# A change to a kernel

A Trainium2 kernel in raw Bass. Each change is traced through the code before it is run; then its result is given, and at the end why.

## The inputs

From the reference program:

~~~python
kernel_name = 'mk_seq_postln_d1_jaxref_r8_5ef821'
~~~

The reference program's inputs, by name, type and shape:

~~~text
L0_attn_x: float32 [4, 256, 256]
L0_attn_wq: float32 [256, 256]
L0_attn_wk: float32 [32, 256]
L0_attn_wv: float32 [32, 256]
L0_attn_wo: float32 [256, 256]
L0_attn_bq: float32 [256]
L0_attn_bk: float32 [32]
L0_attn_bv: float32 [32]
L0_ffn_router_w: float32 [8, 256]
L0_ffn_gate_up_proj: float32 [8, 256, 1024]
L0_ffn_down_proj: float32 [8, 512, 256]
L0_ffn_shared_gate_w: float32 [256, 512]
L0_ffn_shared_up_w: float32 [256, 512]
L0_ffn_shared_down_w: float32 [512, 256]
~~~

## The kernel

This version passes the check below. Parts that the changes do not touch are left out, as marked.

~~~python
import numpy as np
import concourse.bass as bass
from concourse import mybir
from contextlib import ExitStack
FP32 = mybir.dt.float32
FP32R = mybir.dt.float32r
BF16 = mybir.dt.bfloat16
U32 = mybir.dt.uint32
I32 = mybir.dt.int32
ALU = mybir.AluOpType
ACT = mybir.ActivationFunctionType
AX = mybir.AxisListType
P = 128
B, L, E = 4, 256, 256
T = B * L
NT = T // P
KE = E // P
HQ, HKV, D = 16, 2, 16
HALF = D // 2
HR = HQ + HKV
NQKV = (HQ + 2 * HKV) * D
NX, F = 8, 512
KF = F // P
TT = L // P
PAIRS = HQ // 2
NP = B * PAIRS
NG = NP // 2
GB = HQ // 4
CAP = 256
NSLOT = NX * CAP
THETA = 10000.0
EPS = 1e-5
MASKED = -1.0e30
WSET = KE * 2 * F + KF * E
NSETS = 1 + NX
SHARED_BLOCKS = T // CAP
NB = SHARED_BLOCKS + NX
RAW = 3
RING = 3
EARLY = 2
QUARTER = WSET // 4
def misc_uses():
    slots = [[] for _ in range(NP + 1)]
# ... lines 44 to 55 left out
            slots[at + 6] += [("wo", b - 1, 0)]
    first = [("proj", 0, 0), ("proj", 0, 1)] + [("qT", 0, i) for i in range(4)] + [("kT", 0, 0)]
    slots[NP] = [("otr", B - 1, 0), ("otr", B - 1, 1), ("onT", B - 1, 0), ("wo", B - 1, 0)]
    order = first + [u for s in slots for u in s]
    return first, slots, {u: i for i, u in enumerate(order)}
def set_of(block):
    return 0 if block < SHARED_BLOCKS else block - SHARED_BLOCKS + 1
def last_block(s):
    return SHARED_BLOCKS - 1 + s
def part_of(part):
    return slice(0, KE * 2 * F) if part == 0 else slice(KE * 2 * F, WSET)
def quarter(q, half=None):
    if half is None:
        return slice(q * QUARTER, (q + 1) * QUARTER)
    return slice(q * QUARTER + half * QUARTER // 2, q * QUARTER + (half + 1) * QUARTER // 2)
def split_steps():
    steps = {}
    for s in range(EARLY, NSETS):
        free = 0 if s < RING else last_block(s - RING) + 1
        for q in range(4):
            steps.setdefault(divmod(free * KF + 1 + q, KF), []).append((s, q))
    return steps
def raw_loaded(s):
    return 16 * sum(3 if r == 0 else 2 for r in range(s % RAW, s + 1, RAW))
def split_count(s, q):
    return 4 * (s - EARLY) + q + 1
def program(nc, x, xT, wqkvT, bqkv, woT, rwT, wgu, wd, swg, swu, swd, cosq, sinq, cf, cb, out):
    first_uses, slot_uses, use_at = misc_uses()
    split_at = split_steps()
    xs_dram = nc.dram_tensor("xs_dram", (NSLOT, E), FP32).ap()
    ys_dram = nc.dram_tensor("ys_dram", (NSLOT, E), FP32).ap()
    ctx = ExitStack()
    with ctx:
        def sb(name, shape, dt=FP32):
            return ctx.enter_context(nc.sbuf_tensor(name, shape, dt))
        def sem(name):
            return ctx.enter_context(nc.semaphore(name))
# ... lines 93 to 100 left out
        r1 = sb("r1", [P, NT, E])
        rw_s = sb("rw_s", [P, KE, NX])
        rw_r = sb("rw_r", [P, KE, 2, NX], FP32R)
        stats = sb("stats", [P, NT, 6])
        mv = sb("mv", [P, NT, 2])
# ... lines 106 to 113 left out
        score = sb("score", [P, NT])
# ... lines 115 to 128 left out
        def early(name, shape, dt=FP32):
            return attention.enter_context(nc.sbuf_tensor(name, shape, dt))
# ... lines 131 to 150 left out
        oT_s = early("oT_s", [P, GB, L])
        on = early("on", [P, TT, HQ, D])
        onT_s = early("onT_s", [P, TT, KE, P])
        attention.close()
        x1T_h = sb("x1T_h", [P, KE, T], FP32R)
        x1T_l = sb("x1T_l", [P, KE, T], FP32R)
        x1s = sb("x1s", [P, 2, E])
        w_h += [sb(f"w_h{i}", [P, WSET], FP32R) for i in range(EARLY, RING)]
        w_l += [sb(f"w_l{i}", [P, WSET], FP32R) for i in range(EARLY, RING)]
        xs = sb("xs", [P, 2, TT, E])
        ys = sb("ys", [P, 2, TT, E])
        xsT_h = sb("xsT_h", [P, 2, KE, CAP], FP32R)
        xsT_l = sb("xsT_l", [P, 2, KE, CAP], FP32R)
# ... lines 164 to 167 left out
        y_sh = sb("y_sh", [P, NT, E])
        back = sb("back", [P, NT, E])
        bank = [ctx.enter_context(nc.psum_tensor(f"bank{i}", [P, 512], FP32)) for i in range(8)]
        SCORES, PT, OT, MISC = [0, 2], [4, 5], 6, 7
# ... lines 172 to 176 left out
        raw_in = [sem(f"raw_in{i}") for i in range(RAW)]
# ... lines 178 to 190 left out
        x1T_full, x1T_high, x1T_low = sem("x1T_full"), sem("x1T_high"), sem("x1T_low")
        rw_ready = sem("rw_ready")
        logits_full, onehot_ready, rank_full = sem("logits_full"), sem("onehot_ready"), sem("rank_full")
        top_ready, score_ready, slot_ready = sem("top_ready"), sem("score_ready"), sem("slot_ready")
        scaled, zeroed = sem("scaled"), sem("zeroed")
        zero_rows = sem("zero_rows")
        scattered = [sem("scattered0"), sem("scattered1")]
        w_high, w_low_dve, w_low_pool = sem("w_high"), sem("w_low_dve"), sem("w_low_pool")
        early_high, early_low = sem("early_high"), sem("early_low")
        xs_in = [sem("xs_in0"), sem("xs_in1")]
        xsT_full, xsT_high, xsT_low = sem("xsT_full"), sem("xsT_high"), sem("xsT_low")
        gu_full, gate_ready, h_ready, h_high, h_low = (
            sem("gu_full"), sem("gate_ready"), sem("h_ready"), sem("h_high"), sem("h_low"))
        y_full, y_sh_ready, ys_ready = sem("y_full"), sem("y_sh_ready"), sem("ys_ready")
        ys_out = [sem("ys_out0"), sem("ys_out1")]
        got = [sem(f"got{t}") for t in range(NT)]
        var2, std2, done = sem("var2"), sem("std2"), sem("done")
        stored = sem("stored")
        over_ready, over_full, n_over_ready = sem("over_ready"), sem("over_full"), sem("n_over_ready")
        back_zero = sem("back_zero")
        o_w, o_rows, o_xT_full, o_xT, o_gu, o_gate, o_h, o_y, o_sum = (
            sem("o_weights"), sem("o_rows"), sem("o_xT_full"), sem("o_xT"), sem("o_gate_up"),
            sem("o_gate"), sem("o_h"), sem("o_y"), sem("o_sum"))
        block = ctx.enter_context(nc.Block())
        def gu(par, high, f, k, up):
            w = (w_h if high else w_l)[par][:, 0:KE * 2 * F].rearrange("p (k n) -> p k n", k=KE)
            return w[:, k, up * F + f * P:up * F + (f + 1) * P]
        def down(par, high, f):
            w = (w_h if high else w_l)[par][:, KE * 2 * F:].rearrange("p (f n) -> p f n", f=KF)
            return w[:, f, :]
        def overflow(eng):
            eng.wait_ge(n_over_ready, 1)
            return eng.If(eng.value_load(n_over[0:1, 0:1], min_val=0, max_val=T) > 0)
        @block.sync
        def _(sp):
# ... lines 226 to 229 left out
            sp.dma_start(wo_s[:, :, :], woT.rearrange("(k p) n -> p k n", p=P)).then_inc(ld_w, 16)
            sp.dma_start(r1[:, :, :], x.rearrange("(t p) e -> p t e", p=P)).then_inc(ld_r, 16)
            sp.dma_start(rw_s[:, :, :], rwT.rearrange("(k p) n -> p k n", p=P)).then_inc(ld_r, 16)
            sp.wait_ge(zeroed, 1)
# ... lines 234 to 237 left out
            def load_set(s):
                if s >= RAW:
                    if s - RAW < EARLY:
                        sp.wait_ge(early_low, 4 * (s - RAW) + 4)
                    else:
                        sp.wait_ge(w_low_dve, split_count(s - RAW, 3))
                        sp.wait_ge(w_low_pool, split_count(s - RAW, 3))
                r = w_raw[:, s % RAW, :]
                g, d = r[:, 0:KE * 2 * F].rearrange("p (k n) -> p k n", k=KE), r[:, KE * 2 * F:]
                if s == 0:
                    sp.dma_start(g[:, :, 0:F], swg.rearrange("(k p) n -> p k n", p=P)).then_inc(raw_in[0], 16)
                    sp.dma_start(g[:, :, F:], swu.rearrange("(k p) n -> p k n", p=P)).then_inc(raw_in[0], 16)
                    src = swd
                else:
                    sp.dma_start(g, wgu[s - 1].rearrange("(k p) n -> p k n", p=P)).then_inc(raw_in[s % RAW], 16)
                    src = wd[s - 1]
                sp.dma_start(d.rearrange("p (f n) -> p f n", f=KF),
                             src.rearrange("(f p) n -> p f n", p=P)).then_inc(raw_in[s % RAW], 16)
            for s in range(RAW):
                load_set(s)
            for s in range(RAW, 4):
                load_set(s)
            for n in range(SHARED_BLOCKS, NB):
                e = n - SHARED_BLOCKS
                if e == 0:
                    sp.wait_ge(scattered[0], 16 * (NT // 2))
                    sp.wait_ge(scattered[1], 16 * (NT // 2))
                if e >= 2:
                    sp.wait_ge(xsT_full, e - 1)
                sp.dma_start(xs[:, e % 2, :, :],
                             xs_dram[e * CAP:(e + 1) * CAP, :].rearrange("(t p) d -> p t d", p=P)
                             ).then_inc(xs_in[e % 2], 16)
                if e + 4 < NSETS:
                    load_set(e + 4)
                if e >= 1:
                    sp.wait_ge(ys_ready, e)
                    sp.dma_start(ys_dram[(e - 1) * CAP:e * CAP, :].rearrange("(t p) d -> p t d", p=P),
                                 ys[:, (e - 1) % 2, :, :]).then_inc(ys_out[(e - 1) % 2], 16)
            sp.wait_ge(ys_ready, NX)
            sp.dma_start(ys_dram[(NX - 1) * CAP:, :].rearrange("(t p) d -> p t d", p=P),
                         ys[:, (NX - 1) % 2, :, :]).then_inc(ys_out[(NX - 1) % 2], 16)
            with overflow(sp):
                with sp.Fori(0, NX) as e:
                    sp.wait_ge(o_sum, e * SHARED_BLOCKS + 1)
                    g, d = w_raw[:, 0, part_of(0)], w_raw[:, 0, part_of(1)]
                    sp.dma_start(g.rearrange("p (k n) -> p k n", k=KE),
                                 wgu[bass.ds(e, 1)].rearrange("a (k p) n -> p (a k) n", p=P)).then_inc(o_w, 16)
                    sp.dma_start(d.rearrange("p (f n) -> p f n", f=KF),
                                 wd[bass.ds(e, 1)].rearrange("a (f p) n -> p (a f) n", p=P)).then_inc(o_w, 16)
            for t in range(NT):
                sp.wait_ge(done, t + 1)
                sp.dma_start(out[t * P:(t + 1) * P, :], back[:, t, :]).then_inc(stored, 16)
            sp.wait_ge(stored, 16 * NT)
        @block.gpsimd
        def _(pool):
# ... lines 293 to 297 left out
            def split_early(s, q):
                c = quarter(q)
                pool.wait_ge(raw_in[s], raw_loaded(s))
                pool.tensor_scalar(w_h[s][:, c], w_raw[:, s, c], 1.0, None, ALU.mult).then_inc(early_high, 1)
                pool.wait_ge(early_high, 4 * s + q + 1)
                pool.tensor_tensor(w_l[s][:, c], w_raw[:, s, c], w_h[s][:, c].bitcast(FP32),
                                   ALU.subtract).then_inc(early_low, 1)
            early_quarters = [(s, q) for s in range(EARLY) for q in range(4)]
            for b in range(B):
                for t in range(TT):
# ... lines 308 to 312 left out
                    pool.tensor_tensor(rot_s[:, t, :, 0, :], qk[:, :, 1, :], sin_s[:, t, :, 0, :],
                                       ALU.mult).then_inc(rope_sin, 1)
                    pool.tensor_tensor(rot_s[:, t, :, 1, :], qk[:, :, 0, :], sin_s[:, t, :, 1, :],
                                       ALU.mult).then_inc(rope_sin, 1)
                    if b >= 2:
                        pool.wait_ge(pv_done, GB * (b - 1))
# ... lines 319 to 324 left out
            def split_low(s, q):
                pool.wait_ge(w_high, split_count(s, q))
                c = quarter(q, 1)
                pool.tensor_tensor(w_l[s % RING][:, c], w_raw[:, s % RAW, c],
                                   w_h[s % RING][:, c].bitcast(FP32), ALU.subtract).then_inc(w_low_pool, 1)
            pool.wait_ge(slot_ready, 1)
            pool.wait_ge(zero_rows, 16 * NX * TT)
            for t in range(NT):
                pool.wait_ge(scaled, t + 1)
                pool.indirect_dma_start(xs_dram, bass.IndirectOffsetOnAxis(ap=slot_u[:, t:t + 1], axis=0),
                                        x1s[:, t % 2, :], None, bounds_check=NSLOT - 1,
                                        oob_is_err=False).then_inc(scattered[t % 2], 16)
            pool.wait_ge(x1T_full, 1)
            pool.memset(back[:, :, :], 0.0).then_inc(back_zero, 1)
            for s in range(EARLY, NSETS):
                for q in range(4):
                    split_low(s, q)
            pool.wait_ge(back_zero, 1)
            pool.wait_ge(ys_out[0], 16 * (NX // 2))
            pool.wait_ge(ys_out[1], 16 * (NX // 2))
            for t in range(NT):
                pool.indirect_dma_start(back[:, t, :], None, ys_dram,
                                        bass.IndirectOffsetOnAxis(ap=slot_u[:, t:t + 1], axis=0),
                                        bounds_check=NSLOT - 1, oob_is_err=False).then_inc(got[t], 16)
        @block.scalar
        def _(act):
# ... lines 351 to 356 left out
            def high_parts(b, t):
                i = b * TT + t
                act.wait_ge(rope_sum, i + 1)
                if b:
                    act.wait_ge(misc_full, use_at[("kT", b - 1, 0)] + 1)
                act.activation(q4[:, t, :, 0:2, :], rot[:, t, 0:HQ, :].unsqueeze(2).broadcast_to((P, HQ, 2, D)),
                               ACT.Copy).then_inc(q_high, 1)
                act.activation(k4[:, t, :, :, 0, :], rot[:, t, HQ:, :].unsqueeze(2).broadcast_to((P, HKV, 4, D)),
                               ACT.Copy).then_inc(q_high, 1)
            def exps(p):
                b, u = divmod(p, PAIRS)
                act.wait_ge(max_ready, 2 * p + 2)
                if p >= 2:
                    act.wait_ge(pt_full, 2 * (p - 1))
                s = SCORES[p % 2]
                for j in range(2):
                    h = 2 * u + j
                    for t, src, dst in ((1, bank[s][:, j * L:(j + 1) * L], probs[:, p % 2, j, 0:L]),
                                        (0, bank[s + 1][:, j * P:(j + 1) * P], probs[:, p % 2, j, L:L + P])):
                        act.activation(dst, src, ACT.Exp, bias=negmax[:, b, t, h:h + 1],
                                       accum_out=denom[:, b, t, h:h + 1]).then_inc(exp_ready, 1)
# ... lines 378 to 401 left out
            def o_evac(g):
                act.wait_ge(pv_done, g + 1)
                if g >= GB:
                    act.wait_ge(misc_full, use_at[("otr", g // GB - 1, 1)] + 1)
                act.activation(oT_s[:, g % GB, :], bank[OT][:, 0:L], ACT.Copy).then_inc(o_ev, 1)
# ... lines 407 to 429 left out
            def split_high(s, q):
                act.wait_ge(raw_in[s % RAW], raw_loaded(s))
                if s >= RING:
                    act.wait_ge(y_full, last_block(s - RING) + 1)
                c = quarter(q)
                act.activation(w_h[s % RING][:, c], w_raw[:, s % RAW, c], ACT.Copy).then_inc(w_high, 1)
            act.wait_ge(var_ready, 1)
            act.activation(std[:, :], mv[:, :, 1], ACT.Sqrt).then_inc(std_ready, 1)
            for c in range(NT // 2):
                act.wait_ge(x1T_full, c + 1)
# ... lines 440 to 442 left out
            act.wait_ge(top_ready, 1)
            act.activation(score[:, :], top[:, :], ACT.Sigmoid).then_inc(score_ready, 1)
            def silu(n, f):
                i = n * KF + f
                act.wait_ge(gu_full, i + 1)
                if i >= 2:
                    act.wait_ge(h_ready, i - 1)
                act.activation(gate[:, i % 2, :], bank[4 + i % 4][:, 0:CAP], ACT.Silu).then_inc(gate_ready, 1)
            def h_split(n, f):
                i = n * KF + f
                act.wait_ge(h_ready, i + 1)
                if n >= 2:
                    act.wait_ge(y_full, n - 1)
                act.activation(hT_h[:, n % 2, f, :], hT[:, i % 2, :], ACT.Copy).then_inc(h_high, 1)
            def xs_high(e):
                act.wait_ge(xsT_full, e + 1)
                if e >= 2:
                    act.wait_ge(gu_full, (SHARED_BLOCKS + e - 1) * KF)
                act.activation(xsT_h[:, e % 2, :, :], bank[2 + e % 2][:, :].rearrange("p (k q) -> p k q", k=KE),
                               ACT.Copy).then_inc(xsT_high, 1)
            def ys_copy(e):
                n = SHARED_BLOCKS + e
                act.wait_ge(y_full, n + 1)
                if e >= 2:
                    act.wait_ge(ys_out[e % 2], 16 * (e // 2))
                act.activation(ys[:, e % 2, :, :].rearrange("p t d -> p (t d)"), bank[n % 2][:, :],
                               ACT.Copy).then_inc(ys_ready, 1)
            for n in range(NB):
                for f in range(KF):
                    silu(n, f)
                    if f:
                        h_split(n, f - 1)
                    if f == 1 and n > SHARED_BLOCKS:
                        e = n - 1 - SHARED_BLOCKS
                        ys_copy(e)
                    if f == 3 and n + 1 >= SHARED_BLOCKS and n + 1 < NB:
                        xs_high(n + 1 - SHARED_BLOCKS)
                    for s, q in split_at.get((n, f), []):
                        split_high(s, q)
                h_split(n, KF - 1)
            ys_copy(NX - 1)
            with overflow(act):
                with act.Fori(0, NX * SHARED_BLOCKS) as i:
                    for f in range(KF):
                        act.wait_ge(o_gu, i * KF + f + 1)
                        act.wait_ge(o_h, i * KF + f + 1)
                        act.activation(gate[:, 0, :], bank[4][:, 0:CAP], ACT.Silu).then_inc(o_gate, 1)
            act.wait_ge(var2, 1)
            act.activation(std[:, :], mv[:, :, 1], ACT.Sqrt).then_inc(std2, 1)
        @block.vector
        def _(dve):
            links = [0]
            def link(ins):
                links[0] += 1
                ins.then_inc(dve_link, 1)
                dve.wait_ge(dve_link, links[0])
            def low_parts(b, t):
                i = b * TT + t
                dve.wait_ge(q_high, 2 * i + 2)
                dve.tensor_tensor(q4[:, t, :, 2:4, :], rot[:, t, 0:HQ, :].unsqueeze(2).broadcast_to((P, HQ, 2, D)),
                                  q4[:, t, :, 0:2, :].bitcast(FP32), ALU.subtract).then_inc(q_low, 1)
                dve.tensor_tensor(k4[:, t, :, :, 1, :], rot[:, t, HQ:, :].unsqueeze(2).broadcast_to((P, HKV, 4, D)),
                                  k4[:, t, :, :, 0, :].bitcast(FP32), ALU.subtract).then_inc(q_low, 1)
# ... lines 506 to 558 left out
            def maxes(p):
                b, u = divmod(p, PAIRS)
                dve.wait_ge(scores_full, p + 1)
                s = SCORES[p % 2]
                dve.reduce_max(negmax[:, b, 1, 2 * u:2 * u + 2], bank[s][:, :].rearrange("p (h k) -> p h k", h=2),
                               AX.X, negate=True).then_inc(max_ready, 1)
                dve.reduce_max(negmax[:, b, 0, 2 * u:2 * u + 2],
                               bank[s + 1][:, 0:2 * P].rearrange("p (h k) -> p h k", h=2),
                               AX.X, negate=True).then_inc(max_ready, 1)
# ... lines 568 to 604 left out
            def split_low(s, q):
                dve.wait_ge(w_high, split_count(s, q))
                c = quarter(q, 0)
                dve.tensor_tensor(w_l[s % RING][:, c], w_raw[:, s % RAW, c],
                                  w_h[s % RING][:, c].bitcast(FP32), ALU.subtract).then_inc(w_low_dve, 1)
# ... lines 610 to 635 left out
            link(dve.reduce_sum(over[:, :], place[:, :, :], AX.X))
            link(dve.tensor_tensor(over[:, :], slot_f[:, :], over[:, :], ALU.is_ge))
            dve.tensor_copy(over_b[:, :], over[:, :]).then_inc(over_ready, 1)
            link(dve.scalar_tensor_tensor(out=slot_f[:, :], in0=over[:, :], scalar=float(NSLOT),
                                          in1=slot_f[:, :], op0=ALU.mult, op1=ALU.add))
            dve.tensor_copy(slot_u[:, :], slot_f[:, :]).then_inc(slot_ready, 1)
            dve.tensor_tensor(over_mask[:, :, :], onehot[:, :, :],
                              over[:, :].unsqueeze(2).broadcast_to((P, NT, NX)), ALU.mult)
            dve.wait_ge(over_full, 1)
            link(dve.reduce_sum(n_over_f[:, :], bank[3][:, NT * NX:NT * NX + NT], AX.X))
            dve.tensor_copy(n_over[:, :], n_over_f[:, :]).then_inc(n_over_ready, 1)
            dve.wait_ge(score_ready, 1)
            def scale_rows(t):
                if t >= 2:
                    dve.wait_ge(scattered[t % 2], 16 * (t // 2))
                dve.tensor_scalar(x1s[:, t % 2, :], r1[:, t, :], score[:, t:t + 1], None,
                                  ALU.mult).then_inc(scaled, 1)
            def h_product(n, f):
                i = n * KF + f
                dve.wait_ge(gate_ready, i + 1)
                if i >= 2:
                    dve.wait_ge(h_high, i - 1)
                    dve.wait_ge(h_low, i - 1)
                dve.tensor_tensor(hT[:, i % 2, :], bank[4 + i % 4][:, CAP:2 * CAP], gate[:, i % 2, :],
                                  ALU.mult).then_inc(h_ready, 1)
            def h_rest(n, f):
                i = n * KF + f
                dve.wait_ge(h_high, i + 1)
                dve.tensor_tensor(hT_l[:, n % 2, f, :], hT[:, i % 2, :], hT_h[:, n % 2, f, :].bitcast(FP32),
                                  ALU.subtract).then_inc(h_low, 1)
            def xs_low(e):
                dve.wait_ge(xsT_high, e + 1)
                dve.tensor_tensor(xsT_l[:, e % 2, :, :], bank[2 + e % 2][:, :].rearrange("p (k q) -> p k q", k=KE),
                                  xsT_h[:, e % 2, :, :].bitcast(FP32), ALU.subtract).then_inc(xsT_low, 1)
            rows = 0
            for n in range(NB):
                for f in range(KF):
                    h_product(n, f)
                    if f:
                        h_rest(n, f - 1)
                    if f == 1 and 1 <= n <= SHARED_BLOCKS:
                        dve.wait_ge(y_full, n)
                        dve.tensor_tensor(y_sh[:, (n - 1) * TT:n * TT, :],
                                          bank[(n - 1) % 2][:, :].rearrange("p (t e) -> p t e", t=TT),
                                          r1[:, (n - 1) * TT:n * TT, :], ALU.add).then_inc(y_sh_ready, 1)
                    if f == 3 and n + 1 >= SHARED_BLOCKS and n + 1 < NB:
                        xs_low(n + 1 - SHARED_BLOCKS)
                    if rows < NT:
                        scale_rows(rows)
                        rows += 1
                    for s, q in split_at.get((n, f), []):
                        split_low(s, q)
                h_rest(n, KF - 1)
            with overflow(dve):
                dve.sem_inc(o_h, 1)
                dve.sem_inc(o_sum, 1)
                with dve.Fori(0, NX) as e:
                    with dve.Fori(0, SHARED_BLOCKS) as c:
                        i = e * SHARED_BLOCKS + c
                        for t in range(TT):
                            dve.tensor_scalar(xs[:, 0, t, :],
                                              r1[:, bass.ds(c * TT + t, 1), :].rearrange("p a e -> p (a e)"),
                                              score[:, bass.ds(c * TT + t, 1)], None, ALU.mult
                                              ).then_inc(o_rows, 1)
                        dve.wait_ge(o_xT_full, i + 1)
                        dve.tensor_copy(xsT_o, bank[2][:, :].rearrange("p (k c) -> p k c", k=KE)
                                        ).then_inc(o_xT, 1)
                        for f in range(KF):
                            dve.wait_ge(o_gate, i * KF + f + 1)
                            dve.tensor_tensor(hT_o[:, f, :], bank[4][:, CAP:2 * CAP], gate[:, 0, :],
                                              ALU.mult).then_inc(o_h, 1)
                        dve.wait_ge(o_y, i + 1)
                        for t in range(TT):
                            rows = y_sh[:, bass.ds(c * TT + t, 1), :].rearrange("p a e -> p (a e)")
                            last = dve.scalar_tensor_tensor(
                                out=rows, in0=bank[0][:, t * E:(t + 1) * E],
                                scalar=over_mask[:, bass.ds(c * TT + t, 1), bass.ds(e, 1)].rearrange("p a b -> p (a b)"),
                                in1=rows, op0=ALU.mult, op1=ALU.add)
                        last.then_inc(o_sum, 1)
                        dve.wait_ge(o_sum, i + 2)
            for t in range(NT):
                dve.wait_ge(got[t], 16)
                link(dve.tensor_tensor(y_sh[:, t, :], y_sh[:, t, :], back[:, t, :], ALU.add))
                link(dve.bn_stats(stats[:, t, :], y_sh[:, t, :]))
                link(dve.bn_aggr(mv[:, t, :], stats[:, t, :]))
            dve.tensor_scalar(mv[:, :, 1], mv[:, :, 1], EPS, None, ALU.add).then_inc(var2, 1)
            dve.wait_ge(std2, 1)
            link(dve.reciprocal(rstd[:, :], std[:, :]))
            for t in range(NT):
                dve.tensor_scalar(back[:, t, :], y_sh[:, t, :], mv[:, t, 0:1], rstd[:, t:t + 1],
                                  ALU.subtract, ALU.mult).then_inc(done, 1)
        @block.tensor
        def _(pe):
            def scores(p):
# ... lines 730 to 744 left out
                pe.matmul(bank[s + 1][:, 0:2 * P].rearrange("p (h k) -> p h k", h=2), ident_b, mask2,
                          start=False, stop=True).then_inc(scores_full, 1)
            def transpose_probs(p, j):
                pe.wait_ge(exp_ready, 4 * p + 2 * j + 2)
                if p:
                    pe.wait_ge(pt_ev[j], p)
                pr = probs[:, p % 2, j, :]
                for dst, src in ((0, L), (P, 0), (2 * P, P)):
                    last = pe.transpose(bank[PT[j]][:, dst:dst + P], pr[:, src:src + P], ident)
                last.then_inc(pt_full, 1)
# ... lines 755 to 848 left out
                              start=(k == 0), stop=False)
                for k in range(KE):
                    last = pe.matmul(o[:, 0:NX], x1T_l[:, k, t * P:(t + 1) * P], rw_r[:, k, 0, :],
                                     start=False, stop=(k == KE - 1))
            last.then_inc(logits_full, 1)
            def products(n):
                if n < SHARED_BLOCKS:
                    c = slice(n * CAP, (n + 1) * CAP)
                    return [(x1T_h[:, k, c], x1T_l[:, k, c]) for k in range(KE)]
                e = n - SHARED_BLOCKS
                return [(xsT_h[:, e % 2, k, :], xsT_l[:, e % 2, k, :]) for k in range(KE)]
            def weights(s, q):
                if s < EARLY:
                    pe.wait_ge(early_low, 4 * s + q + 1)
                else:
                    pe.wait_ge(w_low_dve, split_count(s, q))
                    pe.wait_ge(w_low_pool, split_count(s, q))
            def gate_up(n, f):
                i = n * KF + f
                par = set_of(n) % RING
                if f == 0:
                    weights(set_of(n), 2)
                    if n >= SHARED_BLOCKS:
                        pe.wait_ge(xsT_low, n - SHARED_BLOCKS + 1)
                if i >= 4:
                    pe.wait_ge(h_ready, i - 3)
                xt = products(n)
                for up in range(2):
                    o = bank[4 + i % 4][:, up * CAP:(up + 1) * CAP]
                    for k in range(KE):
                        pe.matmul(o, gu(par, True, f, k, up), xt[k][0], start=(k == 0), stop=False)
                        pe.matmul(o, gu(par, True, f, k, up), xt[k][1], start=False, stop=False)
                        last = pe.matmul(o, gu(par, False, f, k, up), xt[k][0], start=False, stop=(k == KE - 1))
                last.then_inc(gu_full, 1)
            def down_rows(n):
                par = set_of(n) % RING
                pe.wait_ge(h_low, (n + 1) * KF)
                weights(set_of(n), 3)
                if n >= 2:
                    if n - 2 < SHARED_BLOCKS:
                        pe.wait_ge(y_sh_ready, n - 1)
                    else:
                        pe.wait_ge(ys_ready, n - 1 - SHARED_BLOCKS)
                for t in range(TT):
                    o = bank[n % 2][:, t * E:(t + 1) * E]
                    c = slice(t * P, (t + 1) * P)
                    for f in range(KF):
                        pe.matmul(o, hT_h[:, n % 2, f, c], down(par, True, f), start=(f == 0), stop=False)
                        pe.matmul(o, hT_h[:, n % 2, f, c], down(par, False, f), start=False, stop=False)
                        last = pe.matmul(o, hT_l[:, n % 2, f, c], down(par, True, f), start=False,
                                         stop=(f == KF - 1))
                last.then_inc(y_full, 1)
            def rows_T(e):
                pe.wait_ge(xs_in[e % 2], 16 * (e // 2 + 1))
                if e >= 2:
                    pe.wait_ge(xsT_low, e - 1)
                for k in range(KE):
                    for t in range(TT):
                        last = pe.transpose(bank[2 + e % 2][:, k * CAP + t * P:k * CAP + (t + 1) * P],
                                            xs[:, e % 2, t, k * P:(k + 1) * P], ident)
                last.then_inc(xsT_full, 1)
            for n in range(NB):
                for f in range(KF):
# ... lines 912 to 920 left out
                    if n == 0 and f == 1:
                        pe.wait_ge(over_ready, 1)
                        pe.matmul(bank[3][:, NT * NX:NT * NX + NT], ones_b, over_b[:, :], start=True,
                                  stop=True).then_inc(over_full, 1)
                    if f == 0 and n:
                        down_rows(n - 1)
                    if f == 2 and n + 1 >= SHARED_BLOCKS and n + 1 < NB:
                        rows_T(n + 1 - SHARED_BLOCKS)
            down_rows(NB - 1)
            with overflow(pe):
                with pe.Fori(0, NX) as e, pe.Fori(0, SHARED_BLOCKS) as c:
                    i = e * SHARED_BLOCKS + c
                    pe.wait_ge(o_rows, i * TT + TT)
                    for k in range(KE):
                        for t in range(TT):
                            last = pe.transpose(bank[2][:, k * CAP + t * P:k * CAP + (t + 1) * P],
                                                xs[:, 0, t, k * P:(k + 1) * P], ident)
                    last.then_inc(o_xT_full, 1)
                    pe.wait_ge(o_xT, i + 1)
                    pe.wait_ge(o_w, e * 32 + 32)
                    g, d = w_raw[:, 0, part_of(0)], w_raw[:, 0, part_of(1)]
                    g, d = g.rearrange("p (k n) -> p k n", k=KE), d.rearrange("p (f n) -> p f n", f=KF)
                    for f in range(KF):
                        pe.wait_ge(o_h, i * KF + f + 1)
                        for up in range(2):
                            for k in range(KE):
                                n = up * F + f * P
                                last = pe.matmul(bank[4][:, up * CAP:(up + 1) * CAP], g[:, k, n:n + P],
                                                 xsT_o[:, k, :], start=(k == 0), stop=(k == KE - 1))
                        last.then_inc(o_gu, 1)
                    pe.wait_ge(o_h, i * KF + KF + 1)
                    for t in range(TT):
                        for f in range(KF):
                            last = pe.matmul(bank[0][:, t * E:(t + 1) * E], hT_o[:, f, t * P:(t + 1) * P],
                                             d[:, f, :], start=(f == 0), stop=(f == KF - 1))
                    last.then_inc(o_y, 1)
def constants():
    half = np.arange(HALF, dtype=np.float32) / np.float32(HALF)
# ... lines 959 to 965 left out
    cf = np.concatenate([eye, np.tile(np.arange(NX, dtype=np.float32), (P, 1))], 1)
# ... lines 967 to 971 left out
def kernel(**inputs):
# ... lines 973 to 993 left out
    args = [nc.dram_tensor(n, v.shape, mybir.dt.from_np(v.dtype), kind="ExternalInput").ap()
            for n, v in arrays.items()]
    out = nc.dram_tensor("out", (T, E), FP32, kind="ExternalOutput").ap()
# ... lines 997 to 1000 left out
~~~

## The check

Each version is built for the chip and then run in the instruction-level simulator with its race detector on. The run must end, and the outputs must be finite and agree with the reference within bounds. A version can fail by a data race, a semaphore race, a deadlock, NaN or inf, wrong values, a read of memory that it has not written, or a refusal by the build. The simulator fills memory that was never written with NaN and refuses most reads of bytes that still belong to an earlier tile.

## Change 1, to the kernel above

~~~diff
--- before.py
+++ after.py
@@ -32,9 +32,11 @@
 EPS = 1e-5
 MASKED = -1.0e30
 WSET = KE * 2 * F + KF * E
-NSETS = 1 + NX
-SHARED_BLOCKS = T // CAP
-NB = SHARED_BLOCKS + NX
+NSETS = NX + 2
+CHUNKS = T // CAP
+SH1 = CHUNKS // 2
+NB = CHUNKS + NX
+SH2 = SH1 + NX
 RAW = 3
 RING = 3
 EARLY = 2
@@ -59,9 +61,11 @@
     order = first + [u for s in slots for u in s]
     return first, slots, {u: i for i, u in enumerate(order)}
 def set_of(block):
-    return 0 if block < SHARED_BLOCKS else block - SHARED_BLOCKS + 1
+    return min(max(block - SH1 + 1, 0), NSETS - 1)
+def chunk_of(block):
+    return block if block < SH1 else block - NX if block >= SH2 else None
 def last_block(s):
-    return SHARED_BLOCKS - 1 + s
+    return SH1 - 1 + s
 def part_of(part):
     return slice(0, KE * 2 * F) if part == 0 else slice(KE * 2 * F, WSET)
 def quarter(q, half=None):
@@ -76,7 +80,7 @@
             steps.setdefault(divmod(free * KF + 1 + q, KF), []).append((s, q))
     return steps
 def raw_loaded(s):
-    return 16 * sum(3 if r == 0 else 2 for r in range(s % RAW, s + 1, RAW))
+    return 16 * sum(3 if r in (0, NSETS - 1) else 2 for r in range(s % RAW, s + 1, RAW))
 def split_count(s, q):
     return 4 * (s - EARLY) + q + 1
 def program(nc, x, xT, wqkvT, bqkv, woT, rwT, wgu, wd, swg, swu, swd, cosq, sinq, cf, cb, out):
@@ -154,7 +158,7 @@
         attention.close()
         x1T_h = sb("x1T_h", [P, KE, T], FP32R)
         x1T_l = sb("x1T_l", [P, KE, T], FP32R)
-        x1s = sb("x1s", [P, 2, E])
+        x1s = sb("x1s", [P, NT, E])
         w_h += [sb(f"w_h{i}", [P, WSET], FP32R) for i in range(EARLY, RING)]
         w_l += [sb(f"w_l{i}", [P, WSET], FP32R) for i in range(EARLY, RING)]
         xs = sb("xs", [P, 2, TT, E])
@@ -194,7 +198,7 @@
         top_ready, score_ready, slot_ready = sem("top_ready"), sem("score_ready"), sem("slot_ready")
         scaled, zeroed = sem("scaled"), sem("zeroed")
         zero_rows = sem("zero_rows")
-        scattered = [sem("scattered0"), sem("scattered1")]
+        scattered = sem("scattered")
         w_high, w_low_dve, w_low_pool = sem("w_high"), sem("w_low_dve"), sem("w_low_pool")
         early_high, early_low = sem("early_high"), sem("early_low")
         xs_in = [sem("xs_in0"), sem("xs_in1")]
@@ -244,9 +248,9 @@
                         sp.wait_ge(w_low_pool, split_count(s - RAW, 3))
                 r = w_raw[:, s % RAW, :]
                 g, d = r[:, 0:KE * 2 * F].rearrange("p (k n) -> p k n", k=KE), r[:, KE * 2 * F:]
-                if s == 0:
-                    sp.dma_start(g[:, :, 0:F], swg.rearrange("(k p) n -> p k n", p=P)).then_inc(raw_in[0], 16)
-                    sp.dma_start(g[:, :, F:], swu.rearrange("(k p) n -> p k n", p=P)).then_inc(raw_in[0], 16)
+                if s in (0, NSETS - 1):
+                    sp.dma_start(g[:, :, 0:F], swg.rearrange("(k p) n -> p k n", p=P)).then_inc(raw_in[s % RAW], 16)
+                    sp.dma_start(g[:, :, F:], swu.rearrange("(k p) n -> p k n", p=P)).then_inc(raw_in[s % RAW], 16)
                     src = swd
                 else:
                     sp.dma_start(g, wgu[s - 1].rearrange("(k p) n -> p k n", p=P)).then_inc(raw_in[s % RAW], 16)
@@ -257,11 +261,12 @@
                 load_set(s)
             for s in range(RAW, 4):
                 load_set(s)
-            for n in range(SHARED_BLOCKS, NB):
-                e = n - SHARED_BLOCKS
-                if e == 0:
-                    sp.wait_ge(scattered[0], 16 * (NT // 2))
-                    sp.wait_ge(scattered[1], 16 * (NT // 2))
+            def store_rows(e):
+                sp.wait_ge(ys_ready, e + 1)
+                sp.dma_start(ys_dram[e * CAP:(e + 1) * CAP, :].rearrange("(t p) d -> p t d", p=P),
+                             ys[:, e % 2, :, :]).then_inc(ys_out[e % 2], 16)
+            sp.wait_ge(scattered, 16 * NT)
+            for e in range(NX):
                 if e >= 2:
                     sp.wait_ge(xsT_full, e - 1)
                 sp.dma_start(xs[:, e % 2, :, :],
@@ -269,16 +274,13 @@
                              ).then_inc(xs_in[e % 2], 16)
                 if e + 4 < NSETS:
                     load_set(e + 4)
-                if e >= 1:
-                    sp.wait_ge(ys_ready, e)
-                    sp.dma_start(ys_dram[(e - 1) * CAP:e * CAP, :].rearrange("(t p) d -> p t d", p=P),
-                                 ys[:, (e - 1) % 2, :, :]).then_inc(ys_out[(e - 1) % 2], 16)
-            sp.wait_ge(ys_ready, NX)
-            sp.dma_start(ys_dram[(NX - 1) * CAP:, :].rearrange("(t p) d -> p t d", p=P),
-                         ys[:, (NX - 1) % 2, :, :]).then_inc(ys_out[(NX - 1) % 2], 16)
+                if e >= 2:
+                    store_rows(e - 2)
+            store_rows(NX - 2)
+            store_rows(NX - 1)
             with overflow(sp):
                 with sp.Fori(0, NX) as e:
-                    sp.wait_ge(o_sum, e * SHARED_BLOCKS + 1)
+                    sp.wait_ge(o_sum, e * CHUNKS + 1)
                     g, d = w_raw[:, 0, part_of(0)], w_raw[:, 0, part_of(1)]
                     sp.dma_start(g.rearrange("p (k n) -> p k n", k=KE),
                                  wgu[bass.ds(e, 1)].rearrange("a (k p) n -> p (a k) n", p=P)).then_inc(o_w, 16)
@@ -332,8 +334,8 @@
             for t in range(NT):
                 pool.wait_ge(scaled, t + 1)
                 pool.indirect_dma_start(xs_dram, bass.IndirectOffsetOnAxis(ap=slot_u[:, t:t + 1], axis=0),
-                                        x1s[:, t % 2, :], None, bounds_check=NSLOT - 1,
-                                        oob_is_err=False).then_inc(scattered[t % 2], 16)
+                                        x1s[:, t, :], None, bounds_check=NSLOT - 1,
+                                        oob_is_err=False).then_inc(scattered, 16)
             pool.wait_ge(x1T_full, 1)
             pool.memset(back[:, :, :], 0.0).then_inc(back_zero, 1)
             for s in range(EARLY, NSETS):
@@ -457,11 +459,11 @@
             def xs_high(e):
                 act.wait_ge(xsT_full, e + 1)
                 if e >= 2:
-                    act.wait_ge(gu_full, (SHARED_BLOCKS + e - 1) * KF)
+                    act.wait_ge(gu_full, (SH1 + e - 1) * KF)
                 act.activation(xsT_h[:, e % 2, :, :], bank[2 + e % 2][:, :].rearrange("p (k q) -> p k q", k=KE),
                                ACT.Copy).then_inc(xsT_high, 1)
             def ys_copy(e):
-                n = SHARED_BLOCKS + e
+                n = SH1 + e
                 act.wait_ge(y_full, n + 1)
                 if e >= 2:
                     act.wait_ge(ys_out[e % 2], 16 * (e // 2))
@@ -469,20 +471,18 @@
                                ACT.Copy).then_inc(ys_ready, 1)
             for n in range(NB):
                 for f in range(KF):
+                    if f == 2 and SH1 <= n + 1 < SH2:
+                        xs_high(n + 1 - SH1)
                     silu(n, f)
                     if f:
                         h_split(n, f - 1)
-                    if f == 1 and n > SHARED_BLOCKS:
-                        e = n - 1 - SHARED_BLOCKS
-                        ys_copy(e)
-                    if f == 3 and n + 1 >= SHARED_BLOCKS and n + 1 < NB:
-                        xs_high(n + 1 - SHARED_BLOCKS)
+                    if f == 1 and SH1 <= n - 1 < SH2:
+                        ys_copy(n - 1 - SH1)
                     for s, q in split_at.get((n, f), []):
                         split_high(s, q)
                 h_split(n, KF - 1)
-            ys_copy(NX - 1)
             with overflow(act):
-                with act.Fori(0, NX * SHARED_BLOCKS) as i:
+                with act.Fori(0, NX * CHUNKS) as i:
                     for f in range(KF):
                         act.wait_ge(o_gu, i * KF + f + 1)
                         act.wait_ge(o_h, i * KF + f + 1)
@@ -639,17 +639,14 @@
             link(dve.scalar_tensor_tensor(out=slot_f[:, :], in0=over[:, :], scalar=float(NSLOT),
                                           in1=slot_f[:, :], op0=ALU.mult, op1=ALU.add))
             dve.tensor_copy(slot_u[:, :], slot_f[:, :]).then_inc(slot_ready, 1)
+            dve.wait_ge(score_ready, 1)
+            for t in range(NT):
+                dve.tensor_scalar(x1s[:, t, :], r1[:, t, :], score[:, t:t + 1], None, ALU.mult).then_inc(scaled, 1)
             dve.tensor_tensor(over_mask[:, :, :], onehot[:, :, :],
                               over[:, :].unsqueeze(2).broadcast_to((P, NT, NX)), ALU.mult)
             dve.wait_ge(over_full, 1)
             link(dve.reduce_sum(n_over_f[:, :], bank[3][:, NT * NX:NT * NX + NT], AX.X))
             dve.tensor_copy(n_over[:, :], n_over_f[:, :]).then_inc(n_over_ready, 1)
-            dve.wait_ge(score_ready, 1)
-            def scale_rows(t):
-                if t >= 2:
-                    dve.wait_ge(scattered[t % 2], 16 * (t // 2))
-                dve.tensor_scalar(x1s[:, t % 2, :], r1[:, t, :], score[:, t:t + 1], None,
-                                  ALU.mult).then_inc(scaled, 1)
             def h_product(n, f):
                 i = n * KF + f
                 dve.wait_ge(gate_ready, i + 1)
@@ -667,31 +664,55 @@
                 dve.wait_ge(xsT_high, e + 1)
                 dve.tensor_tensor(xsT_l[:, e % 2, :, :], bank[2 + e % 2][:, :].rearrange("p (k q) -> p k q", k=KE),
                                   xsT_h[:, e % 2, :, :].bitcast(FP32), ALU.subtract).then_inc(xsT_low, 1)
-            rows = 0
+            def chunk(a, c):
+                return a[:, c * TT:(c + 1) * TT, :]
+            def add_shared(n):
+                c = chunk_of(n)
+                dve.wait_ge(y_full, n + 1)
+                dve.tensor_tensor(chunk(y_sh, c), bank[n % 2][:, :].rearrange("p (t e) -> p t e", t=TT),
+                                  chunk(y_sh if n == NB - 1 else r1, c), ALU.add).then_inc(y_sh_ready, 1)
+            def add_routed(c):
+                for t in range(c * TT, (c + 1) * TT):
+                    dve.wait_ge(got[t], 16)
+                    last = dve.tensor_tensor(y_sh[:, t, :], (r1 if c == CHUNKS - 1 else y_sh)[:, t, :],
+                                             back[:, t, :], ALU.add)
+                return last
+            def moments(c):
+                for t in range(c * TT, (c + 1) * TT):
+                    last = dve.bn_stats(stats[:, t, :], y_sh[:, t, :])
+                link(last)
+                for t in range(c * TT, (c + 1) * TT):
+                    last = dve.bn_aggr(mv[:, t, :], stats[:, t, :])
+                return last
             for n in range(NB):
                 for f in range(KF):
+                    if f == 2 and SH1 <= n + 1 < SH2:
+                        xs_low(n + 1 - SH1)
                     h_product(n, f)
                     if f:
                         h_rest(n, f - 1)
-                    if f == 1 and 1 <= n <= SHARED_BLOCKS:
-                        dve.wait_ge(y_full, n)
-                        dve.tensor_tensor(y_sh[:, (n - 1) * TT:n * TT, :],
-                                          bank[(n - 1) % 2][:, :].rearrange("p (t e) -> p t e", t=TT),
-                                          r1[:, (n - 1) * TT:n * TT, :], ALU.add).then_inc(y_sh_ready, 1)
-                    if f == 3 and n + 1 >= SHARED_BLOCKS and n + 1 < NB:
-                        xs_low(n + 1 - SHARED_BLOCKS)
-                    if rows < NT:
-                        scale_rows(rows)
-                        rows += 1
+                    if f == 1 and n and chunk_of(n - 1) is not None:
+                        add_shared(n - 1)
                     for s, q in split_at.get((n, f), []):
                         split_low(s, q)
                 h_rest(n, KF - 1)
+            for c in range(CHUNKS):
+                if c == CHUNKS - 1:
+                    link(add_routed(c))
+                    add_shared(NB - 1)
+                    dve.wait_ge(y_sh_ready, CHUNKS)
+                else:
+                    if c == CHUNKS - 2:
+                        dve.wait_ge(y_sh_ready, CHUNKS - 1)
+                    link(add_routed(c))
+                last = moments(c)
+            link(last)
             with overflow(dve):
                 dve.sem_inc(o_h, 1)
                 dve.sem_inc(o_sum, 1)
                 with dve.Fori(0, NX) as e:
-                    with dve.Fori(0, SHARED_BLOCKS) as c:
-                        i = e * SHARED_BLOCKS + c
+                    with dve.Fori(0, CHUNKS) as c:
+                        i = e * CHUNKS + c
                         for t in range(TT):
                             dve.tensor_scalar(xs[:, 0, t, :],
                                               r1[:, bass.ds(c * TT + t, 1), :].rearrange("p a e -> p (a e)"),
@@ -713,11 +734,9 @@
                                 in1=rows, op0=ALU.mult, op1=ALU.add)
                         last.then_inc(o_sum, 1)
                         dve.wait_ge(o_sum, i + 2)
-            for t in range(NT):
-                dve.wait_ge(got[t], 16)
-                link(dve.tensor_tensor(y_sh[:, t, :], y_sh[:, t, :], back[:, t, :], ALU.add))
-                link(dve.bn_stats(stats[:, t, :], y_sh[:, t, :]))
-                link(dve.bn_aggr(mv[:, t, :], stats[:, t, :]))
+                for c in range(CHUNKS):
+                    last = moments(c)
+                link(last)
             dve.tensor_scalar(mv[:, :, 1], mv[:, :, 1], EPS, None, ALU.add).then_inc(var2, 1)
             dve.wait_ge(std2, 1)
             link(dve.reciprocal(rstd[:, :], std[:, :]))
@@ -852,10 +871,10 @@
                                      start=False, stop=(k == KE - 1))
             last.then_inc(logits_full, 1)
             def products(n):
-                if n < SHARED_BLOCKS:
-                    c = slice(n * CAP, (n + 1) * CAP)
+                if chunk_of(n) is not None:
+                    c = slice(chunk_of(n) * CAP, (chunk_of(n) + 1) * CAP)
                     return [(x1T_h[:, k, c], x1T_l[:, k, c]) for k in range(KE)]
-                e = n - SHARED_BLOCKS
+                e = n - SH1
                 return [(xsT_h[:, e % 2, k, :], xsT_l[:, e % 2, k, :]) for k in range(KE)]
             def weights(s, q):
                 if s < EARLY:
@@ -868,8 +887,8 @@
                 par = set_of(n) % RING
                 if f == 0:
                     weights(set_of(n), 2)
-                    if n >= SHARED_BLOCKS:
-                        pe.wait_ge(xsT_low, n - SHARED_BLOCKS + 1)
+                    if chunk_of(n) is None:
+                        pe.wait_ge(xsT_low, n - SH1 + 1)
                 if i >= 4:
                     pe.wait_ge(h_ready, i - 3)
                 xt = products(n)
@@ -885,10 +904,10 @@
                 pe.wait_ge(h_low, (n + 1) * KF)
                 weights(set_of(n), 3)
                 if n >= 2:
-                    if n - 2 < SHARED_BLOCKS:
-                        pe.wait_ge(y_sh_ready, n - 1)
+                    if chunk_of(n - 2) is None:
+                        pe.wait_ge(ys_ready, n - 1 - SH1)
                     else:
-                        pe.wait_ge(ys_ready, n - 1 - SHARED_BLOCKS)
+                        pe.wait_ge(y_sh_ready, chunk_of(n - 2) + 1)
                 for t in range(TT):
                     o = bank[n % 2][:, t * E:(t + 1) * E]
                     c = slice(t * P, (t + 1) * P)
@@ -924,12 +943,12 @@
                                   stop=True).then_inc(over_full, 1)
                     if f == 0 and n:
                         down_rows(n - 1)
-                    if f == 2 and n + 1 >= SHARED_BLOCKS and n + 1 < NB:
-                        rows_T(n + 1 - SHARED_BLOCKS)
+                    if f == 1 and SH1 <= n + 1 < SH2:
+                        rows_T(n + 1 - SH1)
             down_rows(NB - 1)
             with overflow(pe):
-                with pe.Fori(0, NX) as e, pe.Fori(0, SHARED_BLOCKS) as c:
-                    i = e * SHARED_BLOCKS + c
+                with pe.Fori(0, NX) as e, pe.Fori(0, CHUNKS) as c:
+                    i = e * CHUNKS + c
                     pe.wait_ge(o_rows, i * TT + TT)
                     for k in range(KE):
                         for t in range(TT):
~~~

### Trace

1. The diff, in order.
 - Constants: CHUNKS=4, SH1=2, NB=12, SH2=10, NSETS=10. `set_of`, `chunk_of`, `last_block` and `raw_loaded` are changed.
 - `x1s` grows from [P,2,E] to [P,NT,E], which adds 6 KiB. `scattered` becomes one semaphore.
 - SP: set 9 reloads the shared weights into `w_raw[:,0]`. The `ys` stores come later.
 - Pool: scatter reads `x1s[:, t, :]`.
 - ACT: `xs_high` moves to f==2 before `silu`. The last `ys_copy` joins the loop.
 - DVE: scaling moves before `over_mask`. `add_shared`, `add_routed` and `moments` are new, and `moments` is also called under `overflow(dve)`.
 - PE: new indices in `products`, `gate_up` and `down_rows`. `rows_T` moves to f==1.

2. Block to set. Blocks 0 and 1 give set 0, block 2 gives set 1, block 9 gives set 8, and blocks 10 and 11 give set 9. `last_block(0)`=1 and `last_block(6)`=7 match. `raw_loaded(9)` is 16*(3+2+2+3)=160, which equals the DMAs issued on `raw_in[0]` for sets 0, 3, 6 and 9.

3. Could a weight slot be overwritten early? Set 3 is split at (2,1) to (3,0), and `split_high` waits for `y_full` 2, so block 1 has finished with set 0. Set 9 is split at (8,1) to (9,0) after `y_full` 8, so block 7 (set 6) is done. Block 10 then waits through `weights(9, 2)`. The slot reuse is ordered.

4. Loads on SP. Iteration e loads set e+4 after the splits of set e+1, which end at (e+1,0). Iteration 5 loads set 9 after `split_count(6,3)`=20. The `xs` load for e waits for `xsT_full` e-1, so `rows_T(e-2)` has read that half.

5. Does the earlier `rows_T` deadlock? For e=0, PE at (1,1) waits for `xs_in[0]`, which needs `scattered` 128. Those scatters need `scaled` 8, and DVE now produces that before block 0. Pool scatters before its splits of sets 2 onward. For e=4, PE is at (5,1) and SP iteration 3 needed only `store_rows(1)`, from `ys_copy(1)` at (4,1). The last, e=7, is at (8,1). No cycle appears. Only the total of `scattered` is awaited, so partial DMA completions (the Trainium skill, DMA page, warns about them for a shared semaphore) cannot mislead this wait.

6. Bank 3: could `rows_T(1)` at (2,1) overwrite the overflow count? `gate_up(2,1)` has i=9 and waits for `h_ready` 6. DVE issues `h_product` only after `link(dve.reduce_sum(n_over_f...))`, so that read is done. Bank 2+e%2 is later released by `xsT_low` e-1.

7. Banks 0 and 1. `down_rows(2)` waits for `y_sh_ready` 1, `down_rows(3)` for 2, `down_rows(4)` for `ys_ready` 1 and `down_rows(11)` for `ys_ready` 8. `ys_copy(7)` runs at (10,1), so 8 is reached. `add_shared` runs for blocks 0, 1, 10 and 11 and makes `y_sh_ready` 1 to 4.

8. Tail values. Chunk 3 has no shared sum when `add_routed(3)` runs, so it computes r1 + back. `add_shared(11)` then adds bank 1 to `y_sh`. Chunk 2 waits for `y_sh_ready` 3. Chunks 0 and 1 are covered by the `y_full` 11 wait, since PE's `down_rows(2)` and `down_rows(3)` waited for `y_sh_ready` 1 and 2. Each residual is counted once.

9. Same-engine hazards in `moments`: is the first `bn_stats` of a pair covered by a link on the second? The skill's TensorE page gives DVE as strict FIFO, and the wait follows the increment on the second, so both statistics are complete before `bn_aggr`.

10. The link counter. The helper is

 `links[0] += 1`
 `ins.then_inc(dve_link, 1)`
 `dve.wait_ge(dve_link, links[0])`

 `links[0]` is a Python number advanced while the program is built. The semaphore advances only when an instruction runs. Every call must therefore run exactly once for the later thresholds to hold.

11. Does any call sit on a conditional path? The new lines after `dve.wait_ge(o_sum, i + 2)` are `for c in range(CHUNKS):`, `last = moments(c)` and `link(last)`, indented inside `with overflow(dve):`. That block is `eng.If(... > 0)` on `n_over`. Each `moments(c)` contains one `link(last)`, so four chunks make four, and the final `link(last)` makes five. The old block used `o_sum`, `o_h` and the other `o_*` semaphores and never called `link`. The old `link` calls for the statistics were outside it.

12. The untaken path by hand. Let K be `links[0]` at the `link(last)` just before the If, with `dve_link` at K. Building the body raises `links[0]` to K+5. With `n_over` = 0 the body is skipped and the semaphore stays at K. Execution continues to `var2`, and ACT answers with `std2`. Then `link(dve.reciprocal(rstd[:, :], std[:, :]))` increments `dve_link` to K+1 and waits for K+6. Could something else supply the missing five? Among printed lines only `link` increments `dve_link`, and its callers are on DVE, which is now blocked. No later increment can come.

13. Which path do the inputs take? There are 1024 tokens over 8 experts, a mean of 128 against CAP=256. `n_over` is positive only if one expert draws more than twice the mean. The branch is written as a fallback, and `setup_inputs` is not printed, so a heavily skewed routing is the remaining way out. On the taken path all five increments happen and the count agrees.

14. Blocked state: `done` never rises, because the normalising loop follows the reciprocal. SP stays at `sp.wait_ge(done, t + 1)` with t=0. Nothing is stored to `out`.

15. Space: 6 KiB of growth in `x1s`. The full total cannot be formed because allocations are left out.

16. Weighing. The block rotation, banks and stores close. The conditional `link` calls leave DVE five increments short whenever no token overflows, on every schedule. Nothing earlier was found to fail. The forecast is a hang at the DVE wait after the reciprocal, with overflowing inputs as the main way it could be avoided.

Verdict before the run: it deadlocks (chance of passing: 6 in 100).

### Result

The version deadlocked.

~~~text
DeadlockException: Deadlock detected!
simulate(): machine quiescent with 13 timeline(s) still parked — deadlock:
  The program has branches, so an instruction said to be still to come may never run.
  Core 0: DVE is stuck at I-2342 (TensorScalarPtr, kernel.py:744): dve_link (Sem131) is 47 and must be >= 52. DVE I-2316 (BNStats, kernel.py:682) would have added 1, but DVE has gone past it and it hasn't run.
  Core 0: PE is stuck at I-4453 (EventSemaphore): barrier_Pool_Activation_PE_DVE_SP_release (Sem97) is 0 and must be >= 1. PL I-4460 (EventSemaphore) would add 4, but comes 1 instruction after I-4459, where PL is stuck.
  Core 0: SP is stuck a
~~~

## Trying a fix

Steps 10 to 12 found it. The message's `dve_link` 47 against 52 is K+1 against K+6, so K is 46; the skipped BNStats is one of the five conditional links. A repair keeps `links[0]` unchanged in the branch; `o_sum` can order the recomputed moments there.

~~~diff
--- before.py
+++ after.py
@@ -678,8 +678,8 @@
                                              back[:, t, :], ALU.add)
                 return last
-            def moments(c):
+            def moments(c, join=link):
                 for t in range(c * TT, (c + 1) * TT):
                     last = dve.bn_stats(stats[:, t, :], y_sh[:, t, :])
-                link(last)
+                join(last)
                 for t in range(c * TT, (c + 1) * TT):
                     last = dve.bn_aggr(mv[:, t, :], stats[:, t, :])
@@ -735,7 +735,12 @@
                         last.then_inc(o_sum, 1)
                         dve.wait_ge(o_sum, i + 2)
+                over_links = [NX * CHUNKS + 1]
+                def over_link(ins):
+                    over_links[0] += 1
+                    ins.then_inc(o_sum, 1)
+                    dve.wait_ge(o_sum, over_links[0])
                 for c in range(CHUNKS):
-                    last = moments(c)
-                link(last)
+                    last = moments(c, over_link)
+                over_link(last)
             dve.tensor_scalar(mv[:, :, 1], mv[:, :, 1], EPS, None, ALU.add).then_inc(var2, 1)
             dve.wait_ge(std2, 1)
~~~

With the branch skipped, the reciprocal now raises `dve_link` to 47 and waits for 47. With it taken, `o_sum` stands at 1 + 32 = 33, and five new joins wait for 34 to 38; these increments follow all that SP's waits count, at most 29. No memory is added. The remaining risk is a wrong value or race hidden behind the hang, in the tail that had not yet run, but those stores and waits are unchanged. Chance of passing: 91 in 100.

The patched version passed the check.

The run confirms that the count closes with the branch skipped, and the rest of the tail passed; the patched version was not run on a chip. The patch cures the fault: five increments and their waits on `o_sum` are now run or skipped together. It gives up no part of the change, and no other printed branch calls `link`. The taken path, with its waits for 34 to 38, was not run, so that part rests on the code.

## Why change 1 failed

Increments in an untaken branch never occur, while thresholds fixed during the build still count them. This comes from the code of `link` and the message. Before change 1 every statistics `link` stood outside the `overflow` block, so each call ran exactly once on either path. A chip would hang too, because the wait is unsatisfiable.

The trace in hindsight. The forecast of a hang was right, and steps 10 to 12 decided it. Step 4 is false in "which end at (e+1,0)" for the first two iterations: at e=0 the set is 1, which Pool splits early, and at e=1 it is set 2, whose splits run from (0,1) to (1,0). The waits in `load_set` still order the slot reuse. Step 5 is false in "SP iteration 3 needed only `store_rows(1)`": that iteration also waits for `xsT_full` 2 and, in `load_set(7)`, for `w_low_dve` and `w_low_pool` at 12. Those splits end at (4,0), before (5,1), so its conclusion stands. Step 6 rested partly on left-out lines, since the call of `gate_up` before `rows_T` is not printed. The result settles the doubt of step 13: the inputs left the overflow branch untaken. The pass of the patched version bears out that no earlier fault was hidden on that path.

To carry over. When statements that use a build-time wait counter are placed under a runtime `If` or loop, compare the semaphore with the next threshold after the block on each path, the untaken one included, and for each number of iterations.
